# A change to a kernel

A Trainium2 kernel in raw Bass. Each change is traced through the code before it is run; then its result is given, and at the end why.

## The inputs

The reference program's inputs, by name, type and shape:

~~~text
x: float32 [3125, 128]
src: int32 [53125]
dst: int32 [53125]
L0_gnn_Mw: float32 [3, 128, 256]
L0_gnn_Mb: float32 [3, 128]
L0_gnn_Uw: float32 [3, 128, 1664]
L0_gnn_Ub: float32 [3, 128]
L0_gnn_bn_g: float32 [3, 128]
L0_gnn_bn_b: float32 [3, 128]
L0_gnn_mix_w: float32 [3, 128, 128]
L0_gnn_mix_b: float32 [3, 128]
L0_gnn_ln_g: float32 [3, 128]
L0_gnn_ln_b: float32 [3, 128]
~~~

## The kernel

This version passes the check below. Parts that the changes do not touch are left out, as marked.

~~~python
import math
import concourse.bass as bass
from concourse import mybir
from contextlib import ExitStack
FP32 = mybir.dt.float32
BF16 = mybir.dt.bfloat16
I32 = mybir.dt.int32
ALU = mybir.AluOpType
ACT = mybir.ActivationFunctionType
AX = mybir.AxisListType
P = 128
class Signal:
    def __init__(self, sem, per_layer, before=0):
        self.sem, self.per_layer, self.before = sem, per_layer, before
    def at(self, layer, k):
        return layer * self.per_layer + (self.before + k)
class Chain:
    def __init__(self, eng, sem):
        self.eng, self.sem, self.n = eng, sem, 0
    def step(self, ins):
        ins.then_inc(self.sem, 1)
        self.n += 1
    def wait(self):
        self.eng.wait_ge(self.sem, self.n)
# ... lines 25 to 29 left out
def slot_plan(n_nodes, n_edges, n_tiles):
# ... lines 31 to 37 left out
    for t in range(n_tiles):
        most = 0.05 if t == 0 else P * t
# ... lines 40 to 45 left out
def build(nc, x, src, dst, w_p, b_p, w_q, w_h, w_u, w_mix, v_cols, out):
    N, D = x.shape
    L = w_mix.shape[0]
    E = src.shape[0]
    T = -(-N // P)
    NP = T * P
    LAST = N - (T - 1) * P
    PADS = NP - N
# ... lines 54 to 111 left out
    BB = BINS // 2
    assert BB * T <= 512
    GW = 4
    GROUPS, own_slots, shared_slots = [], [], []
    TOP_SHARED = len(SHARED[T - 1])
    EARLY = {6 + 2 * i: (lo, min(lo + GW, TOP_SHARED)) for i, lo in enumerate(range(0, TOP_SHARED, GW))}
# ... lines 118 to 121 left out
    for a in (0, 1, 2, 3):
        own_slots.append(4)
        shared_slots.append(range(0))
        GROUPS.append((AT[a % 2 * 4], -2, a // 2, 4))
# ... lines 126 to 138 stand in the diff
            k0 += nk - sh
            s0 += sh
            left -= sh
        assert left == 0
        if t in EARLY:
            lo, hi = EARLY[t]
            own_slots.append(0)
# ... lines 146 to 152 stand in the diff
    for n in range(NG):
        slot_total[n % R] += 16 * own_slots[n]
        slot_before.append(slot_total[n % R])
    tile_groups = [[n for n, g in enumerate(GROUPS) if g[0] == t and g[1] >= 0] for t in range(T)]
    early_groups = [n for n, g in enumerate(GROUPS) if g[1] == -1]
    AHEAD = [n for n, g in enumerate(GROUPS) if g[1] == -2]
    END = {tile_groups[t][-1]: t for t in range(T)}
    CLOSE = {tile_groups[t][-1]: t for t in range(T - 1)}
    FAR = T - 4
    CH = [(max(c - 4, 0), min(4, c)) for c in range(T, 0, -4)]
    NC = len(CH)
    chunk_of = {t: c for c, (t0, nt) in enumerate(CH) for t in range(t0, t0 + nt)}
# ... lines 165 to 168 left out
    with ctx:
        def sb(name, shape, dt=FP32):
            return ctx.enter_context(nc.sbuf_tensor(name, shape, dt))
        def sem(name):
            return ctx.enter_context(nc.semaphore(name))
# ... lines 174 to 179 left out
        ident, shift = wide[:, LAST:], wide[:, 0:P]
# ... lines 181 to 213 left out
        rdeg = sb("rdeg", [P, T])
        amp = sb("amp", [P, T])
        att = sb("att", [P, T])
        x_r = sb("x_r", [P, T, D])
        hT = sb("hT", [P, NP])
        uT = sb("uT", [P, NP])
        base = sb("base", [P, T, 5, D])
        TOP, SQR, LOW, S1, S2 = range(5)
        base_flat = base[:, :, :, :].rearrange("p t a d -> p (t a d)")
        G = sb("G", [P, R, GW, W])
        G_flat = G[:, :, :, :].rearrange("p r k f -> p (r k f)")
        def carver(flat, size):
            taken = [0]
            def carve(n):
                at = taken[0]
                taken[0] += n
                assert taken[0] <= size
                return flat[:, at:at + n]
            return carve
        carve = carver(base_flat, 5 * T * D)
# ... lines 234 to 239 left out
        ones_f = carve(P)
        before_f = carve(P)
        ones_b = carve(P // 2).bitcast(BF16)
        before_b = carve(P // 2).bitcast(BF16)
        carve = carver(G_flat, R * GW * W)
        hot_lo = carve(P * HC)[0:EP, :].bitcast(BF16).rearrange("p (b j c) -> p b j c", b=2, c=HC)
        hot_hi = carve(T * HC)[0:EP, :].bitcast(BF16).rearrange("p (b j c) -> p b j c", b=2, c=HC)
        dst_i = carve(EC)[0:EP, :].bitcast(I32)
        digit_i = carve(2 * EC)[0:EP, :].bitcast(I32).rearrange("p (b c) -> p b c", b=2)
        digit_b = carve(EC)[0:EP, :].bitcast(BF16).rearrange("p (b c) -> p b c", b=2)
        carve = carver(G_flat, R * GW * W)
        p_nat = carve(T * W).rearrange("p (t f) -> p t f", f=W)
        rows_flat = carve(T * RW)
# ... lines 253 to 259 stand in the diff
        b_p_sb = sb("b_p_sb", [P, D])
        b_p_low = sb("b_p_low", [P, D])
        w_q_sb = sb("w_q_sb", [P, D])
        w_h_sb = sb("w_h_sb", [P, D])
# ... lines 264 to 270 left out
        v_sb = sb("v_sb", [P, 6])
# ... lines 272 to 281 left out
        ex_row = sb("ex_row", [P, W])
# ... lines 283 to 285 left out
        least_of = sb("least_of", [P, 4])
        least_t = sb("least_t", [4, 1])
        need_f = sb("need_f", [1, 3, 4])
        need_i = sb("need_i", [1, 2, 4], I32)
# ... lines 290 to 298 stand in the diff
        fmv = sb("fmv", [P, 2, 4, 2])
        fsd = sb("fsd", [P, 2, 2, 4])
# ... lines 301 to 306 stand in the diff
        half_turned = Signal(sem("last_extremes_turned"), 1)
        half_copied = Signal(sem("last_extremes_copied"), 1)
        s_cleared = sem("shared_index_cleared")
        s_sidx = sem("shared_index_loaded")
# ... lines 311 to 313 left out
        def transfers(n):
            t = GROUPS[n][0]
            return 16 * sum(len(OWN[t, s]) + sum(p[:2] == (t, s) for p in PARTS) for s in shared_slots[n])
        brought = {n: Signal(sem(f"shared_slots{n}_brought"), transfers(n)) for n in range(NG) if shared_slots[n]}
# ... lines 318 to 354 left out
        base_ready = Signal(sem("bases_ready"), NC)
# ... lines 356 to 369 left out
        gathered = [Signal(sem(f"gathered{i}"), slot_total[i]) for i in range(R)]
        dve_used = Signal(sem("groups_compared"), NG)
        rank_kept = Signal(sem("ranks_kept"), NG)
        s_sorted = sem("first_slots_sorted")
        s_leastT = sem("least_ranks_turned")
# ... lines 375 to 394 stand in the diff
        bn_ready = Signal(sem("bn_folded"), 1)
        bn_var = Signal(sem("bn_variance"), 1)
        s_bnlog = sem("bn_log")
# ... lines 398 to 411 left out
        h_ready = Signal(sem("h_ready"), NC, before=NC)
        p_ps = Signal(sem("p_products"), NC, before=NC)
        p_added = Signal(sem("p_biased"), NC, before=NC)
        p_copied = Signal(sem("p_squared"), NC, before=NC)
# ... lines 416 to 428 left out
        def hot(t):
            return slice(t * P, (t + 1) * P)
# ... lines 431 to 436 left out
        def _(sp):
# ... lines 438 to 452 left out
            sp.dma_start(rows[0:LAST, T - 1, 0:D], x[(T - 1) * P:N, :]).then_inc(s_xn, 16)
# ... lines 454 to 467 left out
            sp.dma_start(index[0:PADS, 0, 0:LENT], by_rank[NP - PADS:NP, OWN_K:OWN_K + LENT]).then_inc(s_infor, 16)
            sp.dma_start(index[0:PADS, 0, LENT:], by_rank[0:PADS, LENT:]).then_inc(s_infor, 16)
            sp.dma_start(index[PADS:P, 0, :], by_rank[PADS:P, :]).then_inc(s_infor, 16)
# ... lines 471 to 477 left out
            def mix_weights(l):
                sp.dma_start(w_mix_sb[:, :], of_layer(w_mix, l)).then_inc(s_wa, 16)
                sp.dma_start(v_sb[:, :], of_layer(v_cols, l)).then_inc(s_wa, 16)
# ... lines 481 to 486 left out
            for c, (t0, nt) in enumerate(CH):
                sp.wait_ge(p_copied.sem, p_copied.at(-1, c + 1))
                sp.dma_start(p_table[t0 * P:(t0 + nt) * P, :].rearrange("(t p) f -> p t f", p=P),
                             base[:, t0:t0 + nt, TOP:SQR + 1, :].rearrange("p t a d -> p t (a d)")).then_inc(s_firstp, 16)
            def shared_rows(l):
# ... lines 492 to 496 left out
                for n, (t, _, _, _) in enumerate(GROUPS):
                    if not shared_slots[n]:
                        continue
                    if n >= R:
                        sp.wait_ge(dve_used.sem, dve_used.at(l, n - R + 1))
                        if l == 0:
                            sp.wait_ge(rank_kept.sem, rank_kept.at(l, kept_to[n - R]))
                    for i, s in enumerate(shared_slots[n]):
                        at = own_slots[n] + i
                        for lo, hi in OWN[t, s]:
                            sp.dma_start(G[lo:hi, n % R, at, 0:2 * D], p_table[t * P + lo:t * P + hi, :])\
                                .then_inc(brought[n].sem, 16)
# ... lines 509 to 529 left out
        def _(pool):
# ... lines 531 to 567 left out
            g.affine_select(out=wide[:, :], in_=wide[:, :], compare_op=ALU.not_equal, fill=1.0,
                            base=LAST, pattern=[[-1, LAST + P]], channel_multiplier=1)
            g.affine_select(out=centre[:, :], in_=centre[:, :], compare_op=ALU.not_equal, fill=1.0 - 1.0 / D,
                            base=0, pattern=[[-1, P]], channel_multiplier=1)
            g.affine_select(out=before_f[:, :], in_=ones_f[:, :], compare_op=ALU.is_gt, fill=0.0,
                            base=0, pattern=[[1, P]], channel_multiplier=-1)
            g.affine_select(out=before_b[:, :], in_=before_b[:, :], compare_op=ALU.is_gt, fill=-1.0,
                            base=0, pattern=[[1, P]], channel_multiplier=-1).then_inc(s_const, 1)
# ... lines 576 to 668 left out
        def _(pe):
            mm = nc.tensor.matmul
            cnt = ps[:, 0, 0:T]
            def count(b, first, last, cnt=cnt):
                for c in range(HC):
                    ins = mm(cnt, hot_lo[:, b, :, c], hot_hi[:, b, :, c],
# ... lines 675 to 685 left out
            mm(ps[:, 2, 32:32 + T], ones_f[:, :], sample[:, :], start=True, stop=True).then_inc(s_spre, 1)
# ... lines 687 to 697 left out
            mm(ps[:, 1, 32:32 + T], ones_f[:, :], deg[:, :], start=True, stop=True).then_inc(s_pre, 1)
            pe.wait_ge(s_bins, 1)
            hb = hot_bin[:, :, :].rearrange("p (q b) t -> p q (b t)", q=2)
            for q in range(2):
                mm(ps[:, 2 + q, 0:BB * T], before_b[:, :], hb[:, q, :], start=True, stop=True)
                ins = mm(ps[:, 4 + q, 0:BB * T], ones_b[:, :], hb[:, q, :], start=True, stop=True)
            ins.then_inc(s_places, 1)
# ... lines 705 to 707 left out
            for s in range(NC + 1):
                if s < NC:
# ... lines 710 to 712 left out
                    for i in range(nt):
                        ins = nc.tensor.transpose(ps[:, s % 2, i * D:(i + 1) * D], rows[:, t0 + i, 0:D], ident[:, :])
                    ins.then_inc(s_nT, 1)
                c = s - 1
                if c >= 0:
# ... lines 718 to 724 left out
                    for i in range(nt):
                        ins = mm(ps[:, 2 + c % 2, i * D:(i + 1) * D], uT[:, hot(t0 + i)], w_p_sb[:, :],
                                 start=False, stop=i == nt - 1)
                    ins.then_inc(s_np, 1)
            pe.wait_ge(s_idx, 1)
            nc.tensor.transpose(ps[0:T, 4, 0:P], small[:, 3, :], ident[:, :]).then_inc(s_gT, 1)
            pe.wait_ge(s_most, 1)
            nc.tensor.transpose(ps[0:1, 5, 0:T], extra_t[:, :], ident[0:T, 0:T]).then_inc(s_mostT, 1)
            def project(l, c):
# ... lines 734 to 739 left out
                for i in range(nt):
                    ins = mm(ps[:, 4 + c % 2, i * D:(i + 1) * D], hT[:, hot(t0 + i)], w_p_sb[:, :],
                             start=True, stop=True)
                ins.then_inc(p_ps.sem, 1)
            pe.wait_ge(s_xr, 16)
            pe.wait_ge(s_extra, 1)
            for s in range(NC + 1):
                if s < NC:
# ... lines 748 to 750 left out
                    for i in range(nt):
                        ins = nc.tensor.transpose(ps[:, s % 2, i * D:(i + 1) * D], x_r[:, t0 + i, :], ident[:, :])
                    ins.then_inc(s_xT, 1)
                if s >= 1:
                    project(-1, s - 1)
            def own_weights(l):
                pe.wait_ge(w_summed.sem, w_summed.at(l, 1))
                mm(ps[:, 5, 0:3 * D], w_q_sb[:, :], w_sum[:, :], start=True, stop=True).then_inc(w_turned.sem, 1)
            def weight_sums(l):
                pe.wait_ge(s_wc, 32 * (l + 2))
                pe.wait_ge(w_ready.sem, w_ready.at(l, 1))
                mm(ps[:, 5, 0:D], ones_d[:, :], w_p_sb[:, :], start=True, stop=True).then_inc(p_shift.sem, 1)
            def lend(l):
                if l < L - 1:
                    pe.wait_ge(p_low.sem, p_low.at(l, 1))
                pe.wait_ge(lent_sums.sem, lent_sums.at(l, 1))
                mm(ps[:, 5, 0:2 * D], shift[0:PADS, :], base[0:PADS, 0, S1:S2 + 1, :].rearrange("p a d -> p (a d)"),
                   start=True, stop=True)
                pe.wait_ge(lent_extremes.sem, lent_extremes.at(l, 1))
                for i, own in ((2, TOP), (3, LOW)):
                    mm(ps[:, 5, i * D:(i + 1) * D], shift[0:PADS, :], base[0:PADS, 0, own, :],
                       start=True, stop=False)
                    ins = mm(ps[:, 5, i * D:(i + 1) * D], ident[0:LAST, :], base[0:LAST, T - 1, own, :],
                             start=False, stop=True)
                ins.then_inc(lent_moved.sem, 1)
            def idle_products(count):
                for _ in range(count):
                    mm(ps[:, 3, :], ident[:, :], hT[:, 0:4 * D], start=True, stop=True)
            def update_last(l):
# ... lines 780 to 786 stand in the diff
                pe.wait_ge(dve_used.sem, dve_used.at(l, tile_groups[t][-5] + 1))
                idle_products(2)
                pe.wait_ge(dve_used.sem, dve_used.at(l, tile_groups[t][-4] + 1))
                idle_products(1)
                pe.wait_ge(agg_copied.sem, agg_copied.at(l, t))
# ... lines 792 to 803 stand in the diff
                    if i == 2:
                        pe.wait_ge(agg_copied.sem, agg_copied.at(l, t + 1))
                    ins = mm(z, aggT[:, t % 2, i * D:(i + 1) * D], w_u_sb[:, i, :], start=False, stop=i == 3)
                ins.then_inc(z_done.sem, 1)
# ... lines 808 to 818 stand in the diff
                if t == 0:
                    pe.wait_ge(w_ready.sem, w_ready.at(l, 1))
# ... lines 821 to 837 stand in the diff
                nc.tensor.transpose(ps[0:4, 2, 0:P], least_of[:, :], ident[:, :]).then_inc(s_leastT, 1)
                pe.wait_ge(s_least, 1)
                nc.tensor.transpose(ps[0:1, 2, P:P + 4], least_t[:, :], ident[0:4, 0:4]).then_inc(s_leastR, 1)
                pe.wait_ge(s_need, 1)
            def stage_a(l):
                own_weights(l)
                for t in range(T):
# ... lines 845 to 848 left out
                    if t <= FAR:
# ... lines 850 to 868 left out
            def mix(l, c):
# ... lines 870 to 872 left out
                mm(ps[:, 0, 0:w], w_mix_bn[:, :], uT[:, cols(c)], start=True, stop=True).then_inc(mixed.sem, 1)
            def variances(l, c):
# ... lines 875 to 878 left out
                mm(ps[:, 1, 0:w], ones_d[:, :], cb[:, 1, c % 2, 0:w], start=True, stop=True).then_inc(var_ps.sem, 1)
# ... lines 880 to 887 left out
            def add_input(l, c):
# ... lines 889 to 896 left out
                for i in range(nt):
                    ins = mm(y[:, i * D:(i + 1) * D], hT[:, hot(t0 + i)], ident[:, :], start=False, stop=i == nt - 1)
                ins.then_inc(f_turned, 1)
            def stage_b(l, next_layer):
                pe.wait_ge(bn_scaled.sem, bn_scaled.at(l, 1))
                for s in range(NC + 2):
                    if s < NC:
                        mix(l, s)
                    if s == 0:
                        pe.wait_ge(bn_ready.sem, bn_ready.at(l, 1))
                        mm(ps[:, 7, 0:1], w_mix_sb[:, :], mv[:, 6:7], start=True, stop=True).then_inc(bias_ps.sem, 1)
# ... lines 908 to 919 left out
        def _(act):
            f = nc.scalar.activation
            for s in range(NC + 1):
                if s < NC:
                    act.wait_ge(s_nT, s + 1)
                    f(uT[:, cols(s)], ps[:, s % 2, 0:CH[s][1] * D], ACT.Copy).then_inc(s_nh, 1)
                c = s - 1
                if c >= 0:
# ... lines 928 to 931 left out
                    f(p_nat[:, t0:t0 + nt, D:2 * D], prod, ACT.Square).then_inc(s_p0, 1)
            def project(l, c):
                t0, nt = CH[c]
                act.wait_ge(p_added.sem, p_added.at(l, c + 1))
                f(base[:, t0:t0 + nt, SQR, :], base[:, t0:t0 + nt, TOP, :], ACT.Square).then_inc(p_copied.sem, 1)
            for s in range(NC + 2):
                if s < NC:
                    act.wait_ge(s_xT, s + 1)
                    f(hT[:, cols(s)], ps[:, s % 2, 0:CH[s][1] * D], ACT.Copy).then_inc(h_ready.sem, 1)
# ... lines 941 to 944 left out
            f(amp[:, :], deg_r[:, :], ACT.Ln, bias=two_c[:, 0:1]).then_inc(s_lnd, 1)
            def bases(l):
                act.wait_ge(p_copied.sem, p_copied.at(l, 0))
                for c, (t0, nt) in reversed(list(enumerate(CH))):
# ... lines 949 to 951 left out
                    for t in range(t0, t0 + nt):
                        ins = f(base[:, t, S1:S2 + 1, :], base[:, t, TOP:SQR + 1, :], ACT.Copy,
                                scale=self_w[:, t:t + 1])
                    ins.then_inc(base_ready.sem, 1)
            def keep_ranks(l, n):
                t, _, k0, _ = GROUPS[n]
                nk = own_slots[n]
                if n == tile_groups[2][0]:
                    act.wait_ge(shared_in.sem, shared_in.at(l, 16 * NOV))
                    f(shared_index[:, :, 0], shared[:, :, 2 * D], ACT.Copy).then_inc(s_skept, 1)
                if nk == 0:
                    return
# ... lines 964 to 990 stand in the diff
                    act.wait_ge(z_done.sem, z_done.at(l, t - 1))
                if t == T - 1:
                    act.wait_ge(half_turned.sem, half_turned.at(l, 1))
                    f(aggT[:, t % 2, 0:2 * D], ps[:, 2, 0:2 * D], ACT.Copy).then_inc(half_copied.sem, 1)
                    act.wait_ge(agg_turned.sem, agg_turned.at(l, t + 1))
# ... lines 996 to 1045 stand in the diff
                if c >= 2:
                    act.wait_ge(centred.sem, centred.at(l, c - 1))
                f(cb[:, 0, c % 2, 0:w], ps[:, 0, 0:w], ACT.Identity, bias=mix_bias[:, 0:1]).then_inc(biased.sem, 1)
            def square_centred(l, c):
# ... lines 1050 to 1053 left out
                f(cb[:, 1, c % 2, 0:w], ps[:, 2 + c % 2, 0:w], ACT.Square).then_inc(csq.sem, 1)
            def inverse_deviation(l, c):
                w = CH[c][1] * D
                act.wait_ge(var_ps.sem, var_ps.at(l, c + 1))
                f(cb[:, 1, c % 2, 0:w], ps[:, 1, 0:w], ACT.Ln, bias=eps_ln[:, 0:1]).then_inc(ln_log.sem, 1)
                act.wait_ge(ln_log.sem, ln_log.at(l, c + 1))
                f(cb[:, 1, c % 2, 0:w], cb[:, 1, c % 2, 0:w], ACT.Exp, scale=-0.5).then_inc(ln_sd.sem, 1)
# ... lines 1061 to 1064 left out
            def final_deviation(c):
                nt = CH[c][1]
                act.wait_ge(f_var, c + 1)
                f(fsd[:, 0, c % 2, 0:nt], fmv[:, c % 2, 0:nt, 1], ACT.Ln, bias=eps_ln[:, 0:1]).then_inc(f_log, 1)
                act.wait_ge(f_log, c + 1)
                f(fsd[:, 0, c % 2, 0:nt], fsd[:, 0, c % 2, 0:nt], ACT.Exp, scale=-0.5).then_inc(f_sd, 1)
            def final_norm(c):
# ... lines 1072 to 1074 left out
                for i in range(CH[c][1]):
                    f(o_sb[:, c % 2, i * D:(i + 1) * D], ps[:, 6 + c % 2, i * D:(i + 1) * D], ACT.Identity,
                      scale=fsd[:, 0, c % 2, i:i + 1], bias=fsd[:, 1, c % 2, i:i + 1]).then_inc(f_done, 1)
            def stage_b(l, next_layer):
                nc.scalar.preload_act_table_set("natural_log_exp_and_others")
                act.wait_ge(bn_var.sem, bn_var.at(l, 1))
                f(mv[:, 3:4], mv[:, 1:2], ACT.Ln, bias=eps_bn[:, 0:1]).then_inc(s_bnlog, 1)
                act.wait_ge(s_bnlog, l + 1)
                f(mv[:, 5:6], mv[:, 3:4], ACT.Exp, scale=-0.5).then_inc(bn_sd.sem, 1)
# ... lines 1084 to 1103 left out
        def _(dve):
            v = nc.vector
            ch = Chain(dve, s_dch)
            TT, TS, STT = v.tensor_tensor, v.tensor_scalar, v.scalar_tensor_tensor
# ... lines 1108 to 1257 left out
            TT(small[:, 3, :], g_r[:, :], plan_sb[:, :], ALU.subtract).then_inc(s_idx, 1)
            dve.wait_ge(s_gT, 1)
            v.tensor_reduce(extra_t[:, :], ps[0:T, 4, 0:P], AX.X, ALU.max).then_inc(s_most, 1)
# ... lines 1261 to 1289 left out
            def accumulate(l, n):
                t, j, _, nk = GROUPS[n]
# ... lines 1292 to 1296 left out
                    return
                if j == 0:
                    return
                dve.wait_ge(gathered[n % R].sem, gathered[n % R].at(l, slot_before[n]))
# ... lines 1301 to 1315 stand in the diff
                    dve.wait_ge(base_ready.sem, base_ready.at(l, NC))
                    if l == 0:
                        dve.wait_ge(s_firstp, 16 * NC)
                if n in AHEAD[2:]:
                    dve.wait_ge(dve_used.sem, dve_used.at(l, n - 1))
                dve.wait_ge(gathered[n % R].sem, gathered[n % R].at(l, slot_before[n]))
                sums = base[:, t:t + 4, S1:S2 + 1, :].rearrange("p t a d -> p t (a d)")
                most, least = base[:, t:t + 4, TOP, :], base[:, t:t + 4, LOW, :]
                here = G[:, n % R, :, 0:D]
                TT(sums, sums, G[:, n % R, :, 0:2 * D], ALU.add)
                TT(most, most, here, ALU.max)
                TT(least, least, here, ALU.min).then_inc(dve_used.sem, 1)
            def order_slots():
                dve.wait_ge(rank_kept.sem, rank_kept.at(0, kept_to[tile_groups[AT[-1]][-1]]))
# ... lines 1330 to 1363 left out
            def least_ranks():
                dve.wait_ge(s_leastT, 1)
                v.tensor_reduce(least_t[:, :], ps[0:4, 2, 0:P], AX.X, ALU.min).then_inc(s_least, 1)
            def chunks_needed():
# ... lines 1368 to 1377 left out
                ch.step(TS(b, a, NC - 2.5, 32.0, ALU.is_gt, ALU.mult))
                ch.step(TS(c, a, 16.0, 16.0, ALU.mult, ALU.add))
# ... lines 1380 to 1382 left out
                ch.step(TS(a, b, 16.0 * NC, None, ALU.min))
                ch.wait()
                ch.step(TS(b, a, 16.0 * NC, None, ALU.add))
                ch.step(v.tensor_copy(need_i[:, 0, :], a))
                ch.wait()
                ch.step(v.tensor_copy(need_i[:, 1, :], b))
                ch.wait()
                dve.sem_inc(s_need, 1)
            def take_singly(l, n):
                t, j, _, nk = GROUPS[n]
                sums, most, least = ps[:, 5, 0:2 * D], ps[:, 5, 2 * D:3 * D], ps[:, 5, 3 * D:4 * D]
                into = sums, most, least
                if n == early_groups[0]:
# ... lines 1396 to 1404 stand in the diff
                    dve.wait_ge(gathered[n % R].sem, gathered[n % R].at(l, slot_before[n]))
                for i in range(nk):
                    row = G[:, n % R, i, 0:2 * D]
                    add = TT(into[0], sums, row, ALU.add)
                    if n in END:
                        add.then_inc(summed.sem, 1)
                        TT(into[1], most, row[:, 0:D], ALU.max).then_inc(dve_used.sem, 1)
                        TT(into[2], least, row[:, 0:D], ALU.min).then_inc(low_ready.sem, 1)
                        return
                    ch.step(add)
                    ch.step(TT(into[1], most, row[:, 0:D], ALU.max))
                    low_of = TT(into[2], least, row[:, 0:D], ALU.min)
                    sums, most, least = into
                    if i < nk - 1:
                        ch.step(low_of)
                        ch.wait()
# ... lines 1421 to 1436 stand in the diff
                if l == 0:
                    dve.wait_ge(s_firstp, 16 * NC)
                rows = base[:, T - 1, S1:S2 + 1, :].rearrange("p a d -> p (a d)")
                ch.step(TT(rows, rows, ps[:, 5, 0:2 * D], ALU.add))
                for i, own, op in ((2, TOP, ALU.max), (3, LOW, ALU.min)):
                    rows = base[:, T - 1, own, :]
                    ch.step(TT(rows, rows, ps[:, 5, i * D:(i + 1) * D], op))
# ... lines 1444 to 1450 left out
            def extras(l):
# ... lines 1452 to 1459 left out
                with dve.If(total > 0):
                    dve.wait_ge(base_ready.sem, base_ready.at(l, NC))
                    if l == 0:
                        dve.wait_ge(s_firstp, 16 * NC)
                    with dve.Fori(0, T) as t:
# ... lines 1465 to 1470 left out
                        with dve.If(more > 0):
                            with dve.Fori(0, more) as j:
# ... lines 1473 to 1488 left out
                                if l:
                                    xc.step(v.tensor_copy(ex_rank[:, :], ex_row[:, 2 * D:W]))
# ... lines 1491 to 1493 left out
                                xc.step(TT(of_base(TOP, 1, t), of_base(TOP, 1, t), got[:, 0:D], ALU.max))
                                xc.step(TT(of_base(LOW, 1, t), of_base(LOW, 1, t), got[:, 0:D], ALU.min))
                                xc.step(TS(used, got, valid, None, ALU.mult))
                                xc.wait()
                                xc.step(TT(of_base(S1, 2, t), of_base(S1, 2, t), used, ALU.add))
                                xc.restart()
                        dve.nop()
                    dve.nop()
# ... lines 1502 to 1523 stand in the diff
                dve.wait_ge(lent_extremes.sem, lent_extremes.at(l, 1))
# ... lines 1525 to 1541 stand in the diff
                ch.step(v.bn_stats(bstats[:, t, :], uT[:, t * P + n:(t + 1) * P]))
            def stage_a(l):
                own_weights(l)
# ... lines 1545 to 1549 left out
                for n in range(NG + 3):
                    if n == 2 and l < L - 1:
                        dve.wait_ge(p_shift.sem, p_shift.at(l, 1))
                        STT(b_p_low[:, :], ps[:, 5, 0:D], -float(D), b_p_sb[:, :],
                            ALU.mult, ALU.add).then_inc(p_low.sem, 1)
                    if n < NG:
                        accumulate(l, n)
                        if n in CLOSE:
# ... lines 1558 to 1581 stand in the diff
                        if l == 0 and END[n - 3] == AT[-1]:
                            order_slots()
                    if l == 0 and n - 5 in END and END[n - 5] == AT[-1]:
# ... lines 1585 to 1590 left out
                ch.step(TS(beta_up[:, :], v_sb[:, 4:5], 1.0, None, ALU.add))
                dve.wait_ge(bn_sd.sem, bn_sd.at(l, 1))
                TS(w_mix_bn[:, :], w_mix_sb[:, :], v_sb[:, 0:1], mv[:, 5:6], ALU.mult, ALU.mult)\
# ... lines 1594 to 1596 left out
                TT(mv[:, 6:7], v_sb[:, 1:2], mv[:, 7:8], ALU.subtract).then_inc(bn_ready.sem, 1)
                dve.wait_ge(bias_ps.sem, bias_ps.at(l, 1))
                TT(mix_bias[:, :], ps[:, 7, 0:1], v_sb[:, 2:3], ALU.add).then_inc(bias_ready.sem, 1)
            def leak(l, c):
                t_c = cb[:, 0, c % 2, 0:CH[c][1] * D]
                dve.wait_ge(biased.sem, biased.at(l, c + 1))
                STT(t_c, t_c, SLOPE, t_c, ALU.mult, ALU.max).then_inc(leaked.sem, 1)
            def norm(l, c):
                w = CH[c][1] * D
                dve.wait_ge(ln_sd.sem, ln_sd.at(l, c + 1))
                STT(hT[:, cols(c)], ps[:, 2 + c % 2, 0:w], v_sb[:, 3:4], cb[:, 1, c % 2, 0:w],
                    ALU.mult, ALU.mult).then_inc(normed.sem, 1)
# ... lines 1609 to 1626 left out
            def final_shift(c):
                nt = CH[c][1]
                dve.wait_ge(f_sd, c + 1)
                STT(fsd[:, 1, c % 2, 0:nt], fmv[:, c % 2, 0:nt, 0], -1.0, fsd[:, 0, c % 2, 0:nt],
                    ALU.mult, ALU.mult).then_inc(f_shift, 1)
# ... lines 1632 to 1655 left out
    L, D = Mw.shape[0], Mw.shape[1]
# ... lines 1657 to 1671 left out
~~~

## The check

Each version is built for the chip and then run in the instruction-level simulator with its race detector on. The run must end, and the outputs must be finite and agree with the reference within bounds. A version can fail by a data race, a semaphore race, a deadlock, NaN or inf, wrong values, a read of memory that it has not written, or a refusal by the build. The simulator fills memory that was never written with NaN and refuses most reads of bytes that still belong to an earlier tile. The race detector takes semaphore waits and drains, with what follows from them, as order. Queue order serves between TensorE's matmuls and transposes, except in the row-tile case below; on another engine it does not order a compute instruction's write after an earlier compute instruction's read, whatever the distance. It also counts as data races, when nothing orders them, two engines on one PSUM bank and 32-partition quadrant, reads included; two matmuls from different row tiles of one tiling mode into one bank and quadrant; and two Pool instructions in which different Q7 cores both read or both write the same 16 partitions, the cores being counted from each operand's start partition. A wait on an engine's compute instruction covers its earlier compute instructions. Most reads of SBUF or PSUM bytes last written under another tensor's name are refused, padding included.

## Change 1, to the kernel above

~~~diff
--- before.py
+++ after.py
@@ -126,13 +126,13 @@
     for t in range(T):
         k0 = 2 if t in AT else 0
         full, rest = divmod(PLAN_T[t] - k0, GW)
-        sizes = [GW] + [rest] * (rest > 0) + [GW] * (full - 1)
+        sizes = [GW] * 2 + [rest] * (rest > 0) + [GW] * (full - 2)
         if t == T - 1:
             full, rest = divmod(PLAN_T[t] - 3, GW)
             sizes = [GW] * full + [rest] * (rest > 0) + [1] * 3
         left, s0 = len(SHARED[t]) if t in SHARED and t < T - 1 else 0, 0
         for j, nk in enumerate(sizes):
-            sh = 0 if t < T - 1 and j == 0 else min(left, nk)
+            sh = 0 if t < T - 1 and j <= 1 else min(left, nk)
             own_slots.append(nk - sh)
             shared_slots.append(range(s0, s0 + sh))
             GROUPS.append((t, j, k0, nk))
@@ -146,7 +146,8 @@
             shared_slots.append(range(lo, hi))
             GROUPS.append((T - 1, -1, 0, hi - lo))
     NG = len(GROUPS)
-    R = 14
+    R = 13
+    NB = 3
     W = 2 * D + 1
     slot_before, slot_total = [], [0] * R
     kept_to = [sum(k > 0 for k in own_slots[:n + 1]) for n in range(NG)]
@@ -253,7 +254,7 @@
         rows = rows_flat.rearrange("p (t f) -> p t f", f=RW)
         rows_i = rows_flat.bitcast(I32).rearrange("p (t f) -> p t f", f=RW)
         carve = carver(G_flat, R * GW * W)
-        carve(10 * GW * W)
+        carve((R - 4) * GW * W)
         cb = carve(3 * 2 * 4 * D).rearrange("p (k b f) -> p k b f", k=3, b=2)
         o_sb = carve(2 * 4 * D).rearrange("p (b f) -> p b f", b=2)
         w_p_sb = sb("w_p_sb", [P, D])
@@ -290,9 +291,9 @@
         tot = sb("tot", [P, 2, 2 * D])
         msq = sb("msq", [P, 2, D])
         var = sb("var", [P, 2, D])
-        agg = sb("agg", [P, 2, 4 * D])
+        agg = sb("agg", [P, NB, 4 * D])
         aggT = sb("aggT", [P, 2, 4 * D])
-        u_sb = sb("u_sb", [P, 2, D])
+        u_sb = sb("u_sb", [P, 2, 3 * D])
         bstats = sb("bstats", [P, T, 6])
         mv = sb("mv", [P, 8])
         fstats = sb("fstats", [P, 4, 6])
@@ -301,6 +302,8 @@
         ps = ctx.enter_context(nc.psum_tensor("ps", [P, 8, 512], FP32))
         run = ps[:, 0:2, :].rearrange("p b (k f) -> p (b k) f", f=2 * D)
         low, top = (ps[:, b, :].rearrange("p (k d) -> p k d", d=D) for b in (3, 6))
+        turned = ps[:, 2, :], ps[:, 7, :]
+        u_ps = ps[:, 4, 3 * D:4 * D]
         s_const = sem("constants_set")
         s_dst = sem("dst_loaded")
         s_plan = sem("plan_set")
@@ -375,20 +378,17 @@
         s_least = sem("least_ranks_known")
         s_leastR = sem("least_ranks_in_a_row")
         s_need = sem("chunks_needed")
-        begun = Signal(sem("tiles_begun"), T - 1)
         summed = Signal(sem("tiles_summed"), T)
         lent_sums = Signal(sem("lent_sums_copied"), 1)
         lent_extremes = Signal(sem("lent_extremes_copied"), 1)
         lent_moved = Signal(sem("lent_rows_moved"), 1)
-        mean_sq = Signal(sem("squared_means"), T)
         low_ready = Signal(sem("extremes_ready"), T)
         var_ready = Signal(sem("variance_ready"), T)
         std_ready = Signal(sem("deviation_ready"), T)
         agg_turned = Signal(sem("aggregates_turned"), T)
         agg_copied = Signal(sem("aggregates_copied"), T)
         z_done = Signal(sem("update_products"), T)
-        z_copied = Signal(sem("update_first_part"), T)
-        u_ready = Signal(sem("update_ready"), T)
+        z_copied = Signal(sem("update_parts_scaled"), T)
         u_turned = Signal(sem("update_turned"), T)
         u_copied = Signal(sem("update_copied"), T)
         bn_scaled = Signal(sem("mix_weights_scaled"), 1)
@@ -780,7 +780,7 @@
                 t, z = T - 1, ps[:, 4, 0:3 * D]
                 parts = (ps[:, 2, 0:2 * D], ps[:, 0, 0:2 * D])
                 pe.wait_ge(base_ready.sem, base_ready.at(l, NC))
-                pe.wait_ge(u_ready.sem, u_ready.at(l, t))
+                pe.wait_ge(z_copied.sem, z_copied.at(l, t))
                 mm(z, hT[:, hot(t)], w_own[:, :], start=True, stop=False)
                 pe.wait_ge(dve_used.sem, dve_used.at(l, tile_groups[t][-6] + 1))
                 idle_products(3)
@@ -792,12 +792,12 @@
                 pe.wait_ge(low_ready.sem, low_ready.at(l, t + 1))
                 for i in range(2):
                     ins = nc.tensor.transpose(parts[0][:, i * D:(i + 1) * D],
-                                              agg[:, t % 2, i * D:(i + 1) * D], ident[:, :])
+                                              agg[:, t % NB, i * D:(i + 1) * D], ident[:, :])
                 ins.then_inc(half_turned.sem, 1)
                 pe.wait_ge(std_ready.sem, std_ready.at(l, t + 1))
                 for i in range(2):
                     ins = nc.tensor.transpose(parts[1][:, i * D:(i + 1) * D],
-                                              agg[:, t % 2, (2 + i) * D:(3 + i) * D], ident[:, :])
+                                              agg[:, t % NB, (2 + i) * D:(3 + i) * D], ident[:, :])
                 ins.then_inc(agg_turned.sem, 1)
                 pe.wait_ge(half_copied.sem, half_copied.at(l, 1))
                 for i in range(4):
@@ -808,11 +808,11 @@
             def turn(l, t):
                 pe.wait_ge(std_ready.sem, std_ready.at(l, t + 1))
                 pe.wait_ge(low_ready.sem, low_ready.at(l, t + 1))
-                if t >= 1:
-                    pe.wait_ge(agg_copied.sem, agg_copied.at(l, t))
+                if t >= 2:
+                    pe.wait_ge(agg_copied.sem, agg_copied.at(l, t - 1))
                 for i in range(4):
-                    ins = nc.tensor.transpose(ps[:, 2, i * D:(i + 1) * D],
-                                              agg[:, t % 2, i * D:(i + 1) * D], ident[:, :])
+                    ins = nc.tensor.transpose(turned[t % 2][:, i * D:(i + 1) * D],
+                                              agg[:, t % NB, i * D:(i + 1) * D], ident[:, :])
                 ins.then_inc(agg_turned.sem, 1)
             def update(l, t):
                 z = ps[:, 4, 0:3 * D]
@@ -821,17 +821,19 @@
                 if t == 0 or chunk_of[t] < chunk_of[t - 1]:
                     pe.wait_ge(base_ready.sem, base_ready.at(l, NC - chunk_of[t]))
                 if t >= 1:
-                    pe.wait_ge(u_ready.sem, u_ready.at(l, t))
+                    pe.wait_ge(z_copied.sem, z_copied.at(l, t))
                 mm(z, hT[:, hot(t)], w_own[:, :], start=True, stop=False)
                 pe.wait_ge(agg_copied.sem, agg_copied.at(l, t + 1))
                 for i in range(4):
                     ins = mm(z, aggT[:, t % 2, i * D:(i + 1) * D], w_u_sb[:, i, :], start=False, stop=i == 3)
                 ins.then_inc(z_done.sem, 1)
             def turn_update(l, t):
-                pe.wait_ge(u_ready.sem, u_ready.at(l, t + 1))
+                pe.wait_ge(z_copied.sem, z_copied.at(l, t + 1))
                 if t >= 1:
                     pe.wait_ge(u_copied.sem, u_copied.at(l, t))
-                nc.tensor.transpose(ps[:, 7, 0:D], u_sb[:, t % 2, :], ident[:, :]).then_inc(u_turned.sem, 1)
+                for i in range(3):
+                    ins = mm(u_ps, u_sb[:, t % 2, i * D:(i + 1) * D], ident[:, :], start=i == 0, stop=i == 2)
+                ins.then_inc(u_turned.sem, 1)
             def rank_bounds():
                 pe.wait_ge(s_sorted, 1)
                 pe.wait_ge(agg_copied.sem, agg_copied.at(0, AT[-1] + 1))
@@ -964,27 +966,9 @@
                 act.wait_ge(gathered[n % R].sem, gathered[n % R].at(l, slot_before[n]))
                 kept = index[:, t:t + nk, k0] if n in AHEAD else index[:, t, k0:k0 + nk]
                 f(kept, G[:, n % R, 0:nk, 2 * D], ACT.Copy).then_inc(rank_kept.sem, 1)
-            def begin(l, t):
-                n = tile_groups[t][0]
-                act.wait_ge(gathered[n % R].sem, gathered[n % R].at(l, slot_before[n]))
-                if n in brought:
-                    act.wait_ge(brought[n].sem, brought[n].at(l, transfers(n)))
-                if t:
-                    act.wait_ge(low_ready.sem, low_ready.at(l, t))
-                f(run, G[:, n % R, :, 0:2 * D], ACT.Copy)
-                f(top, G[:, n % R, :, 0:D], ACT.Copy)
-                f(low, G[:, n % R, :, 0:D], ACT.Copy).then_inc(begun.sem, 1)
-            def square_mean(l, t):
-                act.wait_ge(summed.sem, summed.at(l, t + 1))
-                if t >= 2:
-                    act.wait_ge(var_ready.sem, var_ready.at(l, t - 1))
-                f(msq[:, t % 2, :], tot[:, t % 2, 0:D], ACT.Square, scale=rdeg[:, t:t + 1]).then_inc(mean_sq.sem, 1)
-                if t == 0:
-                    f(base[0:PADS, 0, S1:S2 + 1, :], tot[0:PADS, 0, :].rearrange("p (a d) -> p a d", d=D),
-                      ACT.Copy).then_inc(lent_sums.sem, 1)
             def deviation(l, t):
                 act.wait_ge(var_ready.sem, var_ready.at(l, t + 1))
-                f(agg[:, t % 2, 2 * D:3 * D], agg[:, t % 2, 3 * D:4 * D], ACT.Sqrt,
+                f(agg[:, t % NB, 2 * D:3 * D], agg[:, t % NB, 3 * D:4 * D], ACT.Sqrt,
                   bias=eps_std[:, 0:1]).then_inc(std_ready.sem, 1)
             def copy_turned(l, t):
                 if t >= 2:
@@ -996,50 +980,43 @@
                     f(aggT[:, t % 2, 2 * D:4 * D], ps[:, 0, 0:2 * D], ACT.Copy).then_inc(agg_copied.sem, 1)
                     return
                 act.wait_ge(agg_turned.sem, agg_turned.at(l, t + 1))
-                f(aggT[:, t % 2, :], ps[:, 2, :], ACT.Copy).then_inc(agg_copied.sem, 1)
-            def copy_product(l, t):
+                f(aggT[:, t % 2, :], turned[t % 2], ACT.Copy).then_inc(agg_copied.sem, 1)
+            def scale_products(l, t):
                 act.wait_ge(z_done.sem, z_done.at(l, t + 1))
                 if t >= 2:
                     act.wait_ge(u_turned.sem, u_turned.at(l, t - 1))
-                f(u_sb[:, t % 2, :], ps[:, 4, 0:D], ACT.Copy).then_inc(z_copied.sem, 1)
+                f(u_sb[:, t % 2, 0:D], ps[:, 4, 0:D], ACT.Copy)
+                f(u_sb[:, t % 2, D:2 * D], ps[:, 4, D:2 * D], ACT.Copy, scale=amp[:, t:t + 1])
+                f(u_sb[:, t % 2, 2 * D:3 * D], ps[:, 4, 2 * D:3 * D], ACT.Copy, scale=att[:, t:t + 1])\
+                    .then_inc(z_copied.sem, 1)
             def copy_update(l, t):
                 if t == 0:
                     act.wait_ge(s_wa, 32 * (l + 1))
                 act.wait_ge(u_turned.sem, u_turned.at(l, t + 1))
-                f(uT[:, hot(t)], ps[:, 7, 0:D], ACT.Identity, bias=v_sb[:, 5:6]).then_inc(u_copied.sem, 1)
+                f(uT[:, hot(t)], u_ps, ACT.Identity, bias=v_sb[:, 5:6]).then_inc(u_copied.sem, 1)
             def stage_a(l):
                 bases(l)
-                for n in range(NG + 3):
+                for n in range(NG + 1):
                     if l == 0 and n < NG:
                         keep_ranks(l, n)
-                    if n < NG and GROUPS[n][1] == 0 and GROUPS[n][0] < T - 1:
-                        begin(l, GROUPS[n][0])
+                    if n in END:
+                        t = END[n]
+                        deviation(l, t)
+                        if t > FAR:
+                            copy_turned(l, t)
+                            scale_products(l, t)
+                            copy_update(l, t)
                     if n - 1 in END and END[n - 1] <= FAR:
-                        copy_turned(l, END[n - 1])
-                    if n + 1 in END and END[n + 1] <= FAR:
-                        if END[n + 1] >= 2:
-                            copy_product(l, END[n + 1] - 2)
-                        if END[n + 1] >= 3:
-                            copy_update(l, END[n + 1] - 3)
-                    if n - 1 in END and END[n - 1] == FAR:
-                        copy_update(l, FAR - 2)
-                    if n - 2 in END and END[n - 2] == FAR:
-                        copy_product(l, FAR - 1)
-                    if n - 3 in END and END[n - 3] == FAR:
-                        copy_update(l, FAR - 1)
-                    if n - 4 in END and END[n - 4] == FAR:
-                        copy_product(l, FAR)
-                    if n - 5 in END and END[n - 5] == FAR:
-                        copy_update(l, FAR)
-                    if n - 1 in END and END[n - 1] > FAR:
-                        copy_product(l, END[n - 1])
-                    if n - 3 in END and END[n - 3] > FAR:
-                        copy_update(l, END[n - 3])
-                    if n in END:
-                        square_mean(l, END[n])
-                        deviation(l, END[n])
-                        if END[n] > FAR:
-                            copy_turned(l, END[n])
+                        t = END[n - 1]
+                        copy_turned(l, t)
+                        if t >= 1:
+                            scale_products(l, t - 1)
+                        if t >= 2:
+                            copy_update(l, t - 2)
+                        if t == FAR:
+                            copy_update(l, t - 1)
+                            scale_products(l, t)
+                            copy_update(l, t)
             def add_bias(l, c):
                 w = CH[c][1] * D
                 act.wait_ge(mixed.sem, mixed.at(l, c + 1))
@@ -1301,15 +1278,37 @@
                 if n in brought:
                     dve.wait_ge(brought[n].sem, brought[n].at(l, transfers(n)))
                 if j == 1:
-                    dve.wait_ge(begun.sem, begun.at(l, t + 1))
-                else:
-                    dve.wait_ge(dve_used.sem, dve_used.at(l, n))
-                here = G[:, n % R, 0:nk, 0:D]
-                TT(run[:, 0:nk, :], run[:, 0:nk, :], G[:, n % R, 0:nk, 0:2 * D], ALU.add)
-                TT(top[:, 0:nk, :], top[:, 0:nk, :], here, ALU.max)
-                TT(low[:, 0:nk, :], low[:, 0:nk, :], here, ALU.min).then_inc(dve_used.sem, 2 if j == 1 else 1)
-                if j == 1:
-                    own_rows(l, n)
+                    begin(l, n)
+                    return
+                rows, here = G[:, n % R, 0:nk, 0:2 * D], G[:, n % R, 0:nk, 0:D]
+                before = 2 if j == 2 and t else 0 if j == 2 else 1
+                dve.wait_ge(ch.sem, ch.n - before)
+                ch.step(TT(run[:, 0:nk, :], run[:, 0:nk, :], rows, ALU.add))
+                dve.wait_ge(ch.sem, ch.n - before)
+                ch.step(TT(top[:, 0:nk, :], top[:, 0:nk, :], here, ALU.max))
+                if j == 2:
+                    dve.wait_ge(ch.sem, ch.n - before)
+                dve.wait_ge(dve_used.sem, dve_used.at(l, n))
+                TT(low[:, 0:nk, :], low[:, 0:nk, :], here, ALU.min).then_inc(dve_used.sem, 1)
+            def begin(l, n):
+                t = GROUPS[n][0]
+                a, b = n - 1, n
+                dve.wait_ge(gathered[a % R].sem, gathered[a % R].at(l, slot_before[a]))
+                if t:
+                    dve.wait_ge(summed.sem, summed.at(l, t))
+                    dve.wait_ge(low_ready.sem, low_ready.at(l, t))
+                ch.step(TT(run, G[:, a % R, :, 0:2 * D], G[:, b % R, :, 0:2 * D], ALU.add))
+                ch.step(TT(top, G[:, a % R, :, 0:D], G[:, b % R, :, 0:D], ALU.max))
+                TT(low, G[:, a % R, :, 0:D], G[:, b % R, :, 0:D], ALU.min).then_inc(dve_used.sem, 2)
+                if t == 0 or chunk_of[t] < chunk_of[t - 1]:
+                    dve.wait_ge(base_ready.sem, base_ready.at(l, NC - chunk_of[t]))
+                dve.wait_ge(ch.sem, ch.n - 1)
+                ch.step(TT(run[:, 0, :], run[:, 0, :], base[:, t, S1:S2 + 1, :].rearrange("p a d -> p (a d)"), ALU.add))
+                if t:
+                    dve.wait_ge(ch.sem, ch.n - 1)
+                    ch.step(TT(top[:, 0, :], top[:, 0, :], base[:, t, TOP, :], ALU.max))
+                    dve.wait_ge(dve_used.sem, dve_used.at(l, n + 1))
+                    ch.step(TT(low[:, 0, :], low[:, 0, :], base[:, t, LOW, :], ALU.min))
             def take_ahead(l, n):
                 t = GROUPS[n][0]
                 if n == AHEAD[0]:
@@ -1396,9 +1395,9 @@
                     sums, most, least = (base[:, t, S1:S2 + 1, :].rearrange("p a d -> p (a d)"),
                                          base[:, t, TOP, :], base[:, t, LOW, :])
                 if n in END:
-                    dve.wait_ge(agg_turned.sem, agg_turned.at(l, t - 1))
+                    dve.wait_ge(agg_turned.sem, agg_turned.at(l, t - NB + 1))
                     dve.wait_ge(var_ready.sem, var_ready.at(l, t - 1))
-                    into = tot[:, t % 2, :], agg[:, t % 2, 0:D], agg[:, t % 2, D:2 * D]
+                    into = tot[:, t % 2, :], agg[:, t % NB, 0:D], agg[:, t % NB, D:2 * D]
                 if n in brought:
                     dve.wait_ge(brought[n].sem, brought[n].at(l, transfers(n)))
                 else:
@@ -1421,16 +1420,6 @@
                 low_of.then_inc(dve_used.sem, 1)
                 ch.wait()
                 dve.wait_ge(dve_used.sem, dve_used.at(l, n + 1))
-            def own_rows(l, n):
-                t = GROUPS[n][0]
-                if t == 0 or chunk_of[t] < chunk_of[t - 1]:
-                    dve.wait_ge(base_ready.sem, base_ready.at(l, NC - chunk_of[t]))
-                dve.wait_ge(dve_used.sem, dve_used.at(l, n + 1))
-                ch.step(TT(run[:, 0, :], run[:, 0, :], base[:, t, S1:S2 + 1, :].rearrange("p a d -> p (a d)"), ALU.add))
-                if t:
-                    ch.step(TT(top[:, 0, :], top[:, 0, :], base[:, t, TOP, :], ALU.max))
-                    ch.step(TT(low[:, 0, :], low[:, 0, :], base[:, t, LOW, :], ALU.min))
-                ch.wait()
             def borrow(l):
                 dve.wait_ge(base_ready.sem, base_ready.at(l, NC))
                 dve.wait_ge(lent_moved.sem, lent_moved.at(l, 1))
@@ -1502,22 +1491,26 @@
                 dve.nop()
             def close(l, n):
                 t = GROUPS[n][0]
-                whole, ends = n in END, n in END and t > 0
+                ch.wait()
+                if t >= 2:
+                    dve.wait_ge(var_ready.sem, var_ready.at(l, t - 1))
+                v.tensor_reduce(tot[:, t % 2, :], run.rearrange("p k f -> p f k"), AX.X, ALU.add)\
+                    .then_inc(summed.sem, 1)
+                if t >= NB:
+                    dve.wait_ge(agg_turned.sem, agg_turned.at(l, t - NB + 1))
                 dve.wait_ge(dve_used.sem, dve_used.at(l, n + 1))
-                if t >= 2:
-                    dve.wait_ge(agg_turned.sem, agg_turned.at(l, t - 1))
-                    dve.wait_ge(var_ready.sem, var_ready.at(l, t - 1))
-                sums = v.tensor_reduce(tot[:, t % 2, :], run.rearrange("p k f -> p f k"), AX.X, ALU.add)
-                sums.then_inc(summed.sem, 1) if whole else ch.step(sums)
-                most = v.tensor_reduce(agg[:, t % 2, 0:D], top.rearrange("p k d -> p d k"), AX.X, ALU.max)
-                ch.step(most)
-                least = v.tensor_reduce(agg[:, t % 2, D:2 * D], low.rearrange("p k d -> p d k"), AX.X, ALU.min)
-                least.then_inc(low_ready.sem, 1) if ends else ch.step(least)
-                if not ends:
+                ch.step(v.tensor_reduce(agg[:, t % NB, 0:D], top.rearrange("p k d -> p d k"), AX.X, ALU.max))
+                least = v.tensor_reduce(agg[:, t % NB, D:2 * D], low.rearrange("p k d -> p d k"), AX.X, ALU.min)
+                if t:
+                    least.then_inc(low_ready.sem, 1)
+                else:
+                    ch.step(least)
                     ch.wait()
-                if t == 0:
                     lend(l)
             def lend(l):
+                dve.wait_ge(summed.sem, summed.at(l, 1))
+                v.tensor_copy(base[0:PADS, 0, S1:S2 + 1, :], tot[0:PADS, 0, :].rearrange("p (a d) -> p a d", d=D))\
+                    .then_inc(lent_sums.sem, 1)
                 most, least = agg[:, 0, 0:D], agg[:, 0, D:2 * D]
                 v.tensor_copy(base[0:PADS, 0, TOP, :], most[0:PADS, :])
                 v.tensor_copy(base[0:PADS, 0, LOW, :], least[0:PADS, :]).then_inc(lent_extremes.sem, 1)
@@ -1525,17 +1518,14 @@
                 TT(most, most, base[:, 0, TOP, :], ALU.max)
                 TT(least, least, base[:, 0, LOW, :], ALU.min).then_inc(low_ready.sem, 1)
             def variance(l, t):
-                dve.wait_ge(mean_sq.sem, mean_sq.at(l, t + 1))
-                ch.step(STT(var[:, t % 2, :], tot[:, t % 2, D:2 * D], rdeg[:, t:t + 1], msq[:, t % 2, :],
-                            ALU.mult, ALU.subtract))
-                ch.wait()
-                TS(agg[:, t % 2, 3 * D:4 * D], var[:, t % 2, :], 0.0, None, ALU.max).then_inc(var_ready.sem, 1)
-            def combine(l, t):
-                U, z = u_sb[:, t % 2, :], ps[:, 4, :]
-                dve.wait_ge(z_copied.sem, z_copied.at(l, t + 1))
-                ch.step(STT(U, z[:, D:2 * D], amp[:, t:t + 1], U, ALU.mult, ALU.add))
-                ch.wait()
-                STT(U, z[:, 2 * D:3 * D], att[:, t:t + 1], U, ALU.mult, ALU.add).then_inc(u_ready.sem, 1)
+                s1, s2 = tot[:, t % 2, 0:D], tot[:, t % 2, D:2 * D]
+                dve.wait_ge(summed.sem, summed.at(l, t + 1))
+                ch.step(STT(msq[:, t % 2, :], s1, rdeg[:, t:t + 1], s1, ALU.mult, ALU.mult))
+                ch.wait()
+                ch.step(TT(var[:, t % 2, :], s2, msq[:, t % 2, :], ALU.subtract))
+                ch.wait()
+                TS(agg[:, t % NB, 3 * D:4 * D], var[:, t % 2, :], rdeg[:, t:t + 1], 0.0, ALU.mult, ALU.max)\
+                    .then_inc(var_ready.sem, 1)
             def statistics(l, t):
                 dve.wait_ge(u_copied.sem, u_copied.at(l, t + 1))
                 n = PADS if t == 0 else 0
@@ -1558,24 +1548,11 @@
                             close(l, n)
                         if n in END:
                             variance(l, END[n])
-                    if n in END and END[n] <= FAR:
-                        if END[n] >= 2:
-                            combine(l, END[n] - 2)
-                        if END[n] >= 3:
-                            statistics(l, END[n] - 3)
-                    if n - 1 in END and END[n - 1] == FAR:
-                        statistics(l, FAR - 2)
-                    if n - 2 in END and END[n - 2] == FAR:
-                        combine(l, FAR - 1)
-                    if n - 4 in END and END[n - 4] == FAR:
-                        statistics(l, FAR - 1)
-                        combine(l, FAR)
-                    if n - 5 in END and END[n - 5] == FAR:
-                        statistics(l, FAR)
-                    if n - 2 in END and END[n - 2] > FAR:
-                        combine(l, END[n - 2])
-                    if n - 3 in END and END[n - 3] > FAR:
-                        statistics(l, END[n - 3])
+                    if n in END and END[n] >= 4:
+                        statistics(l, END[n] - 4)
+                    if n == NG - 1:
+                        for t in range(T - 4, T):
+                            statistics(l, t)
                     if n - 3 in END:
                         if END[n - 3] == 2:
                             borrow(l)
~~~

### Trace

1. The hunks, in order.
- Groups: each tile t < T-1 opens with two full groups of GW, and `sh = 0` for j <= 1.
- `R` goes from 14 to 13, `NB = 3` is new, and the `cb` offset becomes `(R - 4) * GW * W`.
- `agg` gets 3 slots, and `u_sb` becomes [P, 2, 3D].
- New PSUM names: `turned` (banks 2 and 7) and `u_ps = ps[:, 4, 3D:4D]`, in the bank of `z = ps[:, 4, 0:3D]`.
- The semaphores `begun`, `mean_sq` and `u_ready` go. PE `update` and `update_last` wait on `z_copied`.
- `turn` alternates banks and waits `agg_copied.at(l, t - 1)`. `turn_update` becomes three accumulating matmuls into `u_ps`.
- ACT loses `begin` and `square_mean`, gains `scale_products` (three reads of bank 4) and a new `stage_a` order.
- DVE gains `begin`, counted chain waits, and new `close`, `lend` and `variance`. `combine` goes, and `statistics` lags four tiles.

2. Shapes. A bank holds 512 fp32 and `ps[:, 2, :]` held 4D, so D = 128. `u_ps` is columns 384:512 of bank 4. The PSUM operands of DVE `begin` are outputs, and later `TT` calls take one PSUM input each, which is legal. `cb` and `o_sb` need 32·128 = 4096 columns, and 4·4·257 = 4112 remain. SBUF: G shrinks by 4112 B, `agg` grows by 2048 B and `u_sb` by 2048 B, a net change of -16 B. The other carves of `G_flat` depend on T and on RW, HC and EC, which are left out.

3. In stage a, bank 4 now has these users.
- PE writes `z` in `update` and `update_last`, signalling `z_done`.
- ACT reads `z` in `scale_products`, signalling `z_copied`.
- PE writes `u_ps` in `turn_update`, signalling `u_turned`.
- ACT reads `u_ps` in `copy_update`, signalling `u_copied`.

Before the change `copy_update` read bank 7, away from the `z` writes. The Trainium skill, "PSUM — Partial Sum Buffer", states that two engines on one bank and quadrant collide even at disjoint columns. Every PE write to bank 4 must therefore be ordered against every ACT read of it.

4. ACT order for t <= FAR: `copy_turned(t)`, `scale_products(t-1)`, `copy_update(t-2)`. At FAR it continues with `copy_update(FAR-1)`, `scale_products(FAR)`, `copy_update(FAR)`. For t > FAR: `copy_turned(t)`, `scale_products(t)`, `copy_update(t)`. The PE order in `stage_a` is left out.

5. Is PE `update(1)` ordered against ACT `copy_update(0)`? `update(1)` waits `z_copied.at(l, 1)` and `agg_copied.at(l, 2)`. The ACT sequence is cT0; cT1, sP0; cT2, sP1, cU0; cT3, sP2, cU1. sP1 waits `z_done` 2, which is the end of `update(1)`, and cU0 is issued after that wait on ACT. All `update(1)` writes precede cU0, so this pair is closed.

6. Is PE `update(2)` ordered against ACT `copy_update(0)`? `update(2)` waits `z_copied.at(l, 2)`, which sP1 raises, and then writes `mm(z, hT[:, hot(t)], w_own, start=True)` into bank 4. cU0 comes after sP1 on ACT, so that wait does not cover it. The second wait, `agg_copied.at(l, 3)`, is cT2, which is earlier still. In the other direction, cU0's only wait on PE is `u_turned.at(l, 1)`, which is `turn_update(0)`, on top of the `z_done` 2 seen earlier.

7. Can PE program order close it? Two orders of `turn_update` against `update` would, the waits of `turn` left aside.
- (a) `turn_update(1)`, which waits `u_copied.at(l, 1)`, is issued before `update(2)`. It needs `z_copied` 2 and `u_copied` 1, both raised in ACT's t = 2 block, so this order is feasible. The PE order would be update(t), turn_update(t), update(t+1). But `turn_update(t)` only covers cU(t-1), and cU1 comes after sP2 on ACT, which waits for `update(2)`. Under (a), `update(2)` follows `turn_update(1)`, which covers cU0. `update(3)` follows `turn_update(2)`, which covers cU1, and `update(2)` precedes cU1 through sP2. This pair closes under (a).
- (b) `turn_update(0)` is issued after `update(2)`. Then `u_turned` covers it.

The order update(1), tU0, update(2), tU1 leaves cU0 against `update(2)` open, unless `turn(3)`, whose `std_ready` wait covers cU0, stands before `update(2)`. The lines that decide among these are left out.

8. A pair that does not depend on the order of step 7: `turn_update(k)` against `scale_products(k+1)`. `turn_update(0)` waits `z_copied` 1 (sP0) and writes `u_ps`. sP1 waits `z_done` 2, and its wait on `u_turned.at(l, t - 1)` applies only for t >= 2. For t = 2 it covers tU0, so sP(t) explicitly covers tU(t-2) only.
- If tU0 precedes `update(1)` on PE (order a), `z_done` 2 covers it.
- If tU0 follows `update(1)` and precedes `update(2)`, nothing orders tU0's write against sP1's read. That is a bank conflict.
- Under (b), tU0 follows `update(2)`, whose wait covers sP1, and sP2 waits `u_turned` 1. But then tU1 follows `update(3)`, which needs sP2 and cT3, and ACT's cU0 precedes both with no cycle. cU0 against `update(3)` is covered by `z_copied` 3. tU1 is covered by `u_copied` 1, and sP3 waits `u_turned` 2. However cU1 follows sP2 and waits on tU1, while `update(3)` needs only sP2, so no deadlock arises, and `update(4)` waits sP3, which comes after cU1. This would hold until FAR.

9. The tail, for t > FAR: ACT runs sP(t), cU(t), then cT(t+1). `update(t+1)` waits `z_copied.at(l, t+1)`, which is sP(t), and writes `z` before its `agg_copied` wait. tU(t) must precede `update(t+1)` on PE. The reason is that the accumulations of `update(t+1)` wait on cT(t+1), which sits behind cU(t), which waits on tU(t), so the other order deadlocks. With tU(t) first, `u_turned` releases cU(t), which reads bank 4. PE goes on, possibly through `turn(t+1)`, to the first `mm(z, ...)` of `update(t+1)`. The waits in `turn(t+1)` are `std_ready.at(l, t+2)`, `low_ready` and `agg_copied.at(l, t)`. `deviation(t+1)` follows cU(t) on ACT, so `std_ready` covers cU(t) when `turn` comes first.

10. `update_last` has no such cover. For t = T-1, the first `mm(z, hT[:, hot(t)], w_own, start=True)` follows only `base_ready` and `z_copied.at(l, T-1)`, which is sP(T-2). cU(T-2) follows sP(T-2) on ACT and waits `u_turned.at(l, T-1)`.
- If tU(T-2) is issued before `update_last`, cU(T-2) reads `u_ps` while PE writes `z`. tU(T-2) covers only `u_copied.at(l, T-2)`, which is cU(T-3), so the pair is unordered.
- If tU(T-2) is issued after, `update_last` waits `std_ready.at(l, T)`, and `deviation(T-1)` sits behind cU(T-2), which waits on tU(T-2). That is a cycle.

The old ACT order placed `copy_update(T-2)` at END+3, and the last tile has at least six groups, so it also preceded `deviation(T-1)`. The unchanged PE code therefore issues tU(T-2) first, and the race stands.

11. The remaining places, briefly. In DVE `begin`, `run` is rewritten after the `summed.at(l, t)` wait, and `top` and `low` after `low_ready.at(l, t)`. With t > 0 the chain steps are a, b, c, d, e. The waits `ch.n - 1` cover a and then b, and at j == 2 `before = 2` covers c, d and e in turn. `variance` computes (s2 - s1²·rdeg)·rdeg, the same quantity as before. Bank 7 is reused in stage b by `ps[:, 7, 0:1]`, which comes after stage a.

12. Weighing. The printed lines leave the PE write of `z` in `update_last` unordered against ACT's `copy_update(T-2)` read of `u_ps`, both in bank 4. The detector counts this on any schedule. Steps 6 to 8 may give an earlier conflict of the same kind, and a deadlock needs a PE order that the old code excludes. The forecast is a PSUM bank data race.

Verdict before the run: it fails with a data race (chance of passing: 6 in 100).

### Result

The version failed with a data race.

~~~text
PsumBankConflict: PSUM bank conflict (core 0): Activation READ(ps) and the earlier PE WRITE(ps) both use PSUM bank 4, partitions 0-31, and nothing orders them: the earlier instruction is PE instruction #574 and engine Activation is only synchronized with PE instructions through #571.
Prior Instruction I-5442 :  PE Matmult out=[dt.float32@ps_set+2432:[[4096, 128], [1, 128]]] in=[dt.float32@wide_ident_set+53:[[181, 128], [1, 128]], dt.float32@u_sb_set+256:[[768, 128], [1, 128]]] start_tensor_calc=False stop_tensor_calc=True tile_size=(128, 128) tile_position=(0, 0)  update:S[update_turned]++1
Current Instruction I-7362 : ACT Activation wait:S[update_products]>=2 out=[dt.float32@u_sb_set+384:[[768, 128], [1, 128]]] in=[dt.float32@ps_set+2048:[[4096, 128], [1, 128]], 0, 1, 0] func=ActivationFunctionType.Copy 
~~~

## Trying a fix

Step 8, second bullet: PE #574 is `turn_update(0)` (`u_sb+256`, `ps+2432`); the read at `ps+2048` is `scale_products(1)`, whose `update_products>=2` reaches only #571. A repair must order `turn_update(t-1)` before `scale_products(t)` and, for steps 6 and 10, `copy_update` before later `z` writes.

~~~diff
--- before.py
+++ after.py
@@ -782,4 +782,5 @@
                 pe.wait_ge(base_ready.sem, base_ready.at(l, NC))
                 pe.wait_ge(z_copied.sem, z_copied.at(l, t))
+                pe.wait_ge(u_copied.sem, u_copied.at(l, t))
                 mm(z, hT[:, hot(t)], w_own[:, :], start=True, stop=False)
                 pe.wait_ge(dve_used.sem, dve_used.at(l, tile_groups[t][-6] + 1))
@@ -823,4 +824,5 @@
                 if t >= 1:
                     pe.wait_ge(z_copied.sem, z_copied.at(l, t))
+                    pe.wait_ge(u_copied.sem, u_copied.at(l, t if t > FAR else t - 1))
                 mm(z, hT[:, hot(t)], w_own[:, :], start=True, stop=False)
                 pe.wait_ge(agg_copied.sem, agg_copied.at(l, t + 1))
@@ -984,6 +986,6 @@
             def scale_products(l, t):
                 act.wait_ge(z_done.sem, z_done.at(l, t + 1))
-                if t >= 2:
-                    act.wait_ge(u_turned.sem, u_turned.at(l, t - 1))
+                if t >= 1:
+                    act.wait_ge(u_turned.sem, u_turned.at(l, t))
                 f(u_sb[:, t % 2, 0:D], ps[:, 4, 0:D], ACT.Copy)
                 f(u_sb[:, t % 2, D:2 * D], ps[:, 4, D:2 * D], ACT.Copy, scale=amp[:, t:t + 1])
@@ -1015,6 +1017,6 @@
                             copy_update(l, t - 2)
                         if t == FAR:
+                            scale_products(l, t)
                             copy_update(l, t - 1)
-                            scale_products(l, t)
                             copy_update(l, t)
             def add_bias(l, c):
~~~

The new waits order both kinds of PE write in bank 4 against both kinds of ACT read. At `FAR`, `scale_products` now precedes `copy_update(t - 1)`, so `z_done` covers `update(FAR)` whichever of it and `turn_update(FAR-1)` PE issues first. The likely PE order admits no cycle. The risk is a left-out placement that deadlocks, or a second fault in the new DVE chain waits or the bank 2 and 7 turns. Passing is somewhat more likely than not. Chance of passing: 64 in 100.

The patched version passed the check.

The run confirms that the four hunks together pass; none was tested alone, and the patched version was not run on a chip. The third hunk's `u_turned.at(l, t)` wait is the one that orders the reported pair. The patch cures the fault with waits and keeps the shared bank, giving up overlap of `turn_update` with the next `scale_products`. "A repair must order" is too strong: the rule would also accept separate banks or, for the reported pair, the opposite order. The forecast's "likely PE order" is a guess at left-out lines.

## Why change 1 failed

The deciding rule is in the message and in the Trainium skill, "PSUM — Partial Sum Buffer": two engines must not use one bank and quadrant at once, even at disjoint columns. Before the change, `turn_update` wrote bank 7 while `copy_product` read bank 4, so separate banks protected the pair.

A chip could be harmed (not run): PE goes straight on to `turn_update(0, 0)` as ACT is released, and a collision mostly gives the reader wrong data.

The trace in hindsight. Step 3 found the shared bank 4, and the second case of step 8 is the reported pair. Step 12 ranked another pair first, that of step 10. The failing run stopped before reaching it; the patched version orders it with the `u_copied` wait in `update_last`, which no run tested alone.

Step 8 is false in "does not depend on the order of step 7": by its own cases the pair is open in one PE order of three.

Steps 7, 8 and 10 rested on the left-out lines of the PE `stage_a`. The message settles the position of `turn_update(0, 0)`, right behind `update(0, 1)`, and so excludes the first and third cases of step 8. It does not show where `turn_update(0, 1)` stands against `update(0, 2)`, on which steps 6 and 7 turn.

To carry over. When a change moves a PSUM region into spare columns of a bank already in use, pair every access to that bank and quadrant by one engine with every access by another, reads with reads included and whatever the columns. Find what orders each pair on every trip, including the first ones, where guarded waits are skipped.
